# Longer opening phase for the first four user blocks: ten chunks of plain fp32 matmuls, aliased weight and bias buffers, reordered loads, sorts and fusing

A Trainium2 kernel in raw Bass, reviewed for correctness before it was run.

## The reference

~~~python
import numpy as np
import jax
import jax.numpy as jnp
def _softmax(x, axis=-1):
    return jax.nn.softmax(x, axis=axis)
def _gelu(x):
    return jax.nn.gelu(x, approximate=True)
def _silu(x):
    return jax.nn.silu(x)
def _sigmoid(x):
    return jax.nn.sigmoid(x)
def _layernorm(x, axis=-1, eps=1e-05):
    m = jnp.mean(x, axis=axis, keepdims=True)
    v = jnp.var(x, axis=axis, keepdims=True)
    return (x - m) / jnp.sqrt(v + eps)
def _scatter_add(tgt, idx, src, axis=0):
    return tgt.at[idx].add(src)
def _segment_sum(src, seg, n):
    return jax.ops.segment_sum(src, seg, n)
kernel_name = 'mk_rec_standalone_d1_rec_r8_3043a9'
def setup_inputs(seed: int=0):
    np.random.seed(seed)
    _w = jnp.asarray
    def _rec_inputs():
        import jax
        import jax.numpy as jnp
        _rk = jax.random.key(seed)
        r_user_rep = -0.000928989 + 1.00043 * jax.random.normal(jax.random.fold_in(_rk, 1), (1024, 512), jnp.float32)
        r_indices = jnp.stack([jax.random.randint(jax.random.fold_in(jax.random.fold_in(_rk, 2), 0), (1024,), 55, 99965, jnp.int32), jax.random.randint(jax.random.fold_in(jax.random.fold_in(_rk, 2), 1), (1024,), 48, 12496, jnp.int32), jax.random.randint(jax.random.fold_in(jax.random.fold_in(_rk, 2), 2), (1024,), 45, 99915, jnp.int32), jax.random.randint(jax.random.fold_in(jax.random.fold_in(_rk, 2), 3), (1024,), 60, 99946, jnp.int32), jax.random.randint(jax.random.fold_in(jax.random.fold_in(_rk, 2), 4), (1024,), 7, 99948, jnp.int32), jax.random.randint(jax.random.fold_in(jax.random.fold_in(_rk, 2), 5), (1024,), 33, 99999, jnp.int32), jax.random.randint(jax.random.fold_in(jax.random.fold_in(_rk, 2), 6), (1024,), 75, 99987, jnp.int32), jax.random.randint(jax.random.fold_in(jax.random.fold_in(_rk, 2), 7), (1024,), 20, 99950, jnp.int32), jax.random.randint(jax.random.fold_in(jax.random.fold_in(_rk, 2), 8), (1024,), 14, 99970, jnp.int32), jax.random.randint(jax.random.fold_in(jax.random.fold_in(_rk, 2), 9), (1024,), 36, 99989, jnp.int32), jax.random.randint(jax.random.fold_in(jax.random.fold_in(_rk, 2), 10), (1024,), 4, 99993, jnp.int32), jax.random.randint(jax.random.fold_in(jax.random.fold_in(_rk, 2), 11), (1024,), 56, 99973, jnp.int32), jax.random.randint(jax.random.fold_in(jax.random.fold_in(_rk, 2), 12), (1024,), 15, 99974, jnp.int32), jax.random.randint(jax.random.fold_in(jax.random.fold_in(_rk, 2), 13), (1024,), 97, 99986, jnp.int32), jax.random.randint(jax.random.fold_in(jax.random.fold_in(_rk, 2), 14), (1024,), 23, 99998, jnp.int32), jax.random.randint(jax.random.fold_in(jax.random.fold_in(_rk, 2), 15), (1024,), 57, 99994, jnp.int32), jax.random.randint(jax.random.fold_in(jax.random.fold_in(_rk, 2), 16), (1024,), 6, 12495, jnp.int32), jax.random.randint(jax.random.fold_in(jax.random.fold_in(_rk, 2), 17), (1024,), 1, 12469, jnp.int32), jax.random.randint(jax.random.fold_in(jax.random.fold_in(_rk, 2), 18), (1024,), 24, 99879, jnp.int32), jax.random.randint(jax.random.fold_in(jax.random.fold_in(_rk, 2), 19), (1024,), 200, 99973, jnp.int32), jax.random.randint(jax.random.fold_in(jax.random.fold_in(_rk, 2), 20), (1024,), 89, 12495, jnp.int32), jax.random.randint(jax.random.fold_in(jax.random.fold_in(_rk, 2), 21), (1024,), 68, 99881, jnp.int32), jax.random.randint(jax.random.fold_in(jax.random.fold_in(_rk, 2), 22), (1024,), 2, 99901, jnp.int32), jax.random.randint(jax.random.fold_in(jax.random.fold_in(_rk, 2), 23), (1024,), 74, 12479, jnp.int32), jax.random.randint(jax.random.fold_in(jax.random.fold_in(_rk, 2), 24), (1024,), 53, 99950, jnp.int32), jax.random.randint(jax.random.fold_in(jax.random.fold_in(_rk, 2), 25), (1024,), 69, 99982, jnp.int32), jax.random.randint(jax.random.fold_in(jax.random.fold_in(_rk, 2), 26), (1024,), 175, 99910, jnp.int32), jax.random.randint(jax.random.fold_in(jax.random.fold_in(_rk, 2), 27), (1024,), 135, 99953, jnp.int32), jax.random.randint(jax.random.fold_in(jax.random.fold_in(_rk, 2), 28), (1024,), 19, 99994, jnp.int32), jax.random.randint(jax.random.fold_in(jax.random.fold_in(_rk, 2), 29), (1024,), 122, 99955, jnp.int32), jax.random.randint(jax.random.fold_in(jax.random.fold_in(_rk, 2), 30), (1024,), 8, 99927, jnp.int32), jax.random.randint(jax.random.fold_in(jax.random.fold_in(_rk, 2), 31), (1024,), 13, 99979, jnp.int32), jax.random.randint(jax.random.fold_in(jax.random.fold_in(_rk, 2), 32), (1024,), 120, 99930, jnp.int32), jax.random.randint(jax.random.fold_in(jax.random.fold_in(_rk, 2), 33), (1024,), 5, 99972, jnp.int32), jax.random.randint(jax.random.fold_in(jax.random.fold_in(_rk, 2), 34), (1024,), 81, 99879, jnp.int32), jax.random.randint(jax.random.fold_in(jax.random.fold_in(_rk, 2), 35), (1024,), 2, 99958, jnp.int32), jax.random.randint(jax.random.fold_in(jax.random.fold_in(_rk, 2), 36), (1024,), 2, 99998, jnp.int32), jax.random.randint(jax.random.fold_in(jax.random.fold_in(_rk, 2), 37), (1024,), 57, 99983, jnp.int32), jax.random.randint(jax.random.fold_in(jax.random.fold_in(_rk, 2), 38), (1024,), 63, 99987, jnp.int32), jax.random.randint(jax.random.fold_in(jax.random.fold_in(_rk, 2), 39), (1024,), 35, 99956, jnp.int32), jax.random.randint(jax.random.fold_in(jax.random.fold_in(_rk, 2), 40), (1024,), 1, 12490, jnp.int32), jax.random.randint(jax.random.fold_in(jax.random.fold_in(_rk, 2), 41), (1024,), 27, 99969, jnp.int32), jax.random.randint(jax.random.fold_in(jax.random.fold_in(_rk, 2), 42), (1024,), 0, 12495, jnp.int32), jax.random.randint(jax.random.fold_in(jax.random.fold_in(_rk, 2), 43), (1024,), 25, 99926, jnp.int32), jax.random.randint(jax.random.fold_in(jax.random.fold_in(_rk, 2), 44), (1024,), 28, 99839, jnp.int32), jax.random.randint(jax.random.fold_in(jax.random.fold_in(_rk, 2), 45), (1024,), 5, 99986, jnp.int32), jax.random.randint(jax.random.fold_in(jax.random.fold_in(_rk, 2), 46), (1024,), 20, 99986, jnp.int32), jax.random.randint(jax.random.fold_in(jax.random.fold_in(_rk, 2), 47), (1024,), 4, 99981, jnp.int32), jax.random.randint(jax.random.fold_in(jax.random.fold_in(_rk, 2), 48), (1024,), 55, 99954, jnp.int32), jax.random.randint(jax.random.fold_in(jax.random.fold_in(_rk, 2), 49), (1024,), 21, 99978, jnp.int32)], axis=1)
        return (r_user_rep, r_indices)
    r_user_rep, r_indices = _rec_inputs()
    def _L0_rec_setup():
        import jax, jax.numpy as jnp
        import numpy as np
        key = jax.random.key(seed)
        ks = jax.random.split(key, 6)
        B, K, V, H = (256, 50, 12500, 512)
        return {'user_rep': jax.random.normal(ks[0], (B, H), dtype=jnp.float32), 'indices': jax.random.randint(ks[1], (B, K), 0, V, dtype=jnp.int64), 'item_embeddings': jax.random.normal(ks[2], (V, H), dtype=jnp.float32), 'W_fuse': jax.random.normal(ks[3], (2 * H, H), dtype=jnp.float32) * (1.0 / np.sqrt(2 * H)), 'b_fuse': jnp.zeros((H,), dtype=jnp.float32), 'W_proj': jax.random.normal(ks[4], (H, V), dtype=jnp.float32) * (1.0 / np.sqrt(H)), 'b_proj': jnp.zeros((V,), dtype=jnp.float32)}
    _L0_rec_all = _L0_rec_setup()
    _L0_rec_in = {k: v for k, v in _L0_rec_all.items() if k in ('item_embeddings', 'W_fuse', 'b_fuse', 'W_proj', 'b_proj')}
    del _L0_rec_all
    return {'r_user_rep': r_user_rep, 'r_indices': r_indices, 'L0_rec_item_embeddings': _L0_rec_in['item_embeddings'], 'L0_rec_W_fuse': _L0_rec_in['W_fuse'], 'L0_rec_b_fuse': _L0_rec_in['b_fuse'], 'L0_rec_W_proj': _L0_rec_in['W_proj'], 'L0_rec_b_proj': _L0_rec_in['b_proj']}
def reference(r_user_rep, r_indices, L0_rec_item_embeddings, L0_rec_W_fuse, L0_rec_b_fuse, L0_rec_W_proj, L0_rec_b_proj):
    import jax
    import jax.numpy as jnp
    def _L0_rec_ref(user_rep, indices, item_embeddings, W_fuse, b_fuse, W_proj, b_proj):
        import jax, jax.numpy as jnp
        import numpy as np
        retrieved = jnp.mean(item_embeddings[indices], axis=1)
        fused_input = jnp.concatenate([user_rep, retrieved], axis=1)
        fused_rep = fused_input @ W_fuse + b_fuse
        logits = fused_rep @ W_proj + b_proj
        return logits
    y = _L0_rec_ref(r_user_rep, r_indices, L0_rec_item_embeddings, L0_rec_W_fuse, L0_rec_b_fuse, L0_rec_W_proj, L0_rec_b_proj)
    return y
_drawn_inputs = setup_inputs
def setup_inputs(seed=0):
    import zlib
    import numpy as np
    out = dict(_drawn_inputs(seed))
    spreads = {'L0_rec_b_fuse': (0.0, 0.1), 'L0_rec_b_proj': (0.0, 0.1)}
    factors = {}
    for name, (base, spread) in spreads.items():
        noise = np.random.default_rng([zlib.crc32(name.encode()), seed]).standard_normal(out[name].shape)
        drawn = base * np.exp(spread * noise) if base else spread * noise
        out[name] = jnp.asarray(drawn.astype(out[name].dtype))
    for name, factor in factors.items():
        out[name] = (out[name] * factor).astype(out[name].dtype)
    return out
~~~

## The kernel before

This version passed the check below.

~~~python
import concourse.bass as bass
from concourse import mybir
from contextlib import ExitStack
P = 128
USERS, BAG, H, V = 1024, 50, 512, 12500
BLOCKS = USERS // P
KT = H // P
CHUNK = 500
CHUNKS = V // CHUNK
SLOTS = 5
ROUNDS = CHUNKS // SLOTS
GROUP = BLOCKS // 2
BANKS = 5
FAST = 24
RING = 8
LAST = V - 1
ACCS = 2
SUM_STEPS = 2 + FAST + 1
AHEAD = 2
LOAD_AFTER = ((0, 8), (0, 16), (0, 22), (1, 2), (1, 4))
REPLACED = -1.0e9
def program(nc, user_t, indices, items, w_fuse, b_fuse, w_proj, b_proj, out):
    f32, f32r, i32 = mybir.dt.float32, mybir.dt.float32r, mybir.dt.int32
    ALU, ACT, AX = mybir.AluOpType, mybir.ActivationFunctionType, mybir.AxisListType
    w_view = w_proj.rearrange("(t p) n -> p t n", p=P)
    ctx = ExitStack()
    with ctx:
        def sb(name, shape, dt=f32):
            return ctx.enter_context(nc.sbuf_tensor(name, shape, dt))
        def sem(name):
            return ctx.enter_context(nc.semaphore(name))
        chunk_bytes, fused_bytes = KT * CHUNK * 4, KT * USERS * 4
        arena = sb("arena", [P, (SLOTS * chunk_bytes + fused_bytes) // 4])
        at = nc.lookup_mloc(arena).addr
        w_raw = nc.alloc_sbuf_tensor_at("w_raw", [P, SLOTS, KT, CHUNK], f32, offset=at)
        w_lo = nc.alloc_sbuf_tensor_at("w_lo", [P, SLOTS, KT, CHUNK], f32r, offset=at)
        user_part = nc.alloc_sbuf_tensor_at("user_part", [P, KT, USERS], f32, offset=at + SLOTS * chunk_bytes)
        fused_lo = nc.alloc_sbuf_tensor_at("fused_lo", [P, KT, USERS], f32r, offset=at + SLOTS * chunk_bytes)
        w_hi = sb("w_hi", [P, SLOTS, KT, CHUNK], f32r)
        fused_hi = sb("fused_hi", [P, KT, USERS], f32r)
        bias = sb("bias", [P, SLOTS, CHUNK])
        stage = sb("stage", [P, BANKS, CHUNK])
        rows = sb("rows", [P, RING, H])
        spill_row = sb("spill_row", [P, H])
        acc = sb("acc", [P, ACCS, H])
        bag = sb("bag", [P, H])
        mean_t = sb("mean_t", [P, H])
        fused = sb("fused", [P, KT, P])
        wf = sb("wf", [P, 2 * KT, H])
        bf = sb("bf", [P, KT])
        ut = sb("ut", [P, KT, USERS])
        last_row = sb("last_row", [P, H])
        raw_index = sb("raw_index", [P, BLOCKS, BAG], i32)
        wrap = sb("wrap", [P, BLOCKS, BAG])
        key = sb("key", [P, BLOCKS, BAG])
        top = sb("top", [P, BLOCKS, FAST])
        index = sb("index", [P, BLOCKS, FAST], i32)
        mask = sb("mask", [P, BLOCKS, FAST])
        rest_index = sb("rest_index", [P, BLOCKS, BAG], i32)
        rest_mask = sb("rest_mask", [P, BLOCKS, BAG])
        n_last = sb("n_last", [P, BLOCKS])
        now_index = sb("now_index", [P, 2, FAST], i32)
        now_mask = sb("now_mask", [P, FAST])
        spill_index = sb("spill_index", [P, 1], i32)
        spill_mask = sb("spill_mask", [P, 1])
        rest_max = sb("rest_max", [P, 1])
        rest_any = sb("rest_any", [P, 1])
        ones = sb("ones", [P, 1])
        spills = sb("spills", [1, 1], i32)
        ident = sb("ident", [P, P])
        bank = [ctx.enter_context(nc.psum_tensor(f"bank{n}", [P, 512], f32)) for n in range(8)]
        ps_mean, ps_fused, ps_flag = bank[BANKS], bank[BANKS + 1], bank[BANKS + 2]
        index_in, last_in = sem("index_in"), sem("last_in")
        wf_user_in, wf_item_in = sem("wf_user_in"), sem("wf_item_in")
        users_in = [sem("users_in0"), sem("users_in1")]
        w_in = [sem(f"w_in{s}") for s in range(SLOTS)]
        w_hi_done, w_lo_done = sem("w_hi_done"), sem("w_lo_done")
        row_in = [sem(f"row_in{r}") for r in range(RING)]
        sort_step, sorted_blocks = sem("sort_step"), sem("sorted_blocks")
        sum_step = sem("sum_step")
        ident_zeroed, ident_done, ones_done = sem("ident_zeroed"), sem("ident_done"), sem("ones_done")
        rows_zeroed, index_now = sem("rows_zeroed"), sem("index_now")
        rest_flagged, flag_summed, flag_ready = sem("rest_flagged"), sem("flag_summed"), sem("flag_ready")
        fetch_asked, store_asked, spill_closed = sem("fetch_asked"), sem("store_asked"), sem("spill_closed")
        spill_named, spill_in, spill_added = sem("spill_named"), sem("spill_in"), sem("spill_added")
        user_done, user_kept = sem("user_done"), sem("user_kept")
        bag_turned, mean_ready = sem("bag_turned"), sem("mean_ready")
        fuse_done, fused_ready, fused_hi_done, fused_lo_done = (
            sem("fuse_done"), sem("fused_ready"), sem("fused_hi_done"), sem("fused_lo_done"))
        unit_done = sem("unit_done")
        evacuated = [sem(f"evacuated{k}") for k in range(BANKS)]
        stored = [sem(f"stored{k}") for k in range(BANKS)]
        def added(b, n):
            return b * SUM_STEPS + 2 + n
        per_round = SLOTS * GROUP
        def units(j, g):
            return [(g * GROUP + m, j * GROUP + m) for m in range(GROUP)]
        def number(i, u, g):
            return (g * ROUNDS + i) * per_round + u
        def uses(i, u, g):
            return (g * ROUNDS + i) * (per_round // BANKS) + u // BANKS
        def flat(t):
            return t[:, :, :].rearrange("p b k -> p (b k)")
        block = ctx.enter_context(nc.Block())
        @block.sync
        def _(sp):
            def load(slot, chunk_start):
                sp.dma_start(w_raw[:, slot, :, :], w_view[:, :, bass.ds(chunk_start, CHUNK)]).then_inc(w_in[slot], 16)
                sp.dma_start(bias[:, slot, :],
                             b_proj[:, bass.ds(chunk_start, CHUNK)].to_broadcast([P, CHUNK])).then_inc(w_in[slot], 16)
            def load_users(half):
                sp.dma_start(ut[:, :, half * 512:half * 512 + 512],
                             user_t.rearrange("(t p) n -> p t n", p=P)[:, :, half * 512:half * 512 + 512]
                             ).then_inc(users_in[half], 16)
            def store(b, chunk_start, k):
                sp.dma_start(out[b * P:(b + 1) * P, bass.ds(chunk_start, CHUNK)], stage[:, k, :]).then_inc(stored[k], 16)
            sp.dma_start(raw_index[:, :, :], indices.rearrange("(b p) k -> p b k", p=P)).then_inc(index_in, 16)
            wf_view = w_fuse.rearrange("(t p) n -> p t n", p=P)
            sp.dma_start(wf[:, 0:KT, :], wf_view[:, 0:KT, :]).then_inc(wf_user_in, 16)
            load_users(0)
            sp.dma_start(last_row[:, :], items[LAST:V, :].to_broadcast([P, H])).then_inc(last_in, 16)
            with nc.allow_non_contiguous_dma(reason="512 biases, once"):
                sp.dma_start(bf[:, :], b_fuse.rearrange("(t p) -> p t", p=P)).then_inc(wf_user_in, 16)
            sp.wait_ge(sum_step, added(0, 1))
            sp.dma_start(wf[:, KT:2 * KT, :], wf_view[:, KT:2 * KT, :]).then_inc(wf_item_in, 16)
            for slot, (b, rows_added) in enumerate(LOAD_AFTER):
                sp.wait_ge(sum_step, added(b, rows_added))
                load(slot, slot * CHUNK)
            for b in range(GROUP):
                for j in range(SLOTS):
                    sp.wait_ge(evacuated[j], b + 1)
                    store(b, j * CHUNK, j)
                    if b == 0 and j == 0:
                        load_users(1)
                    if b == GROUP - 1 and j < SLOTS - 1:
                        load(j, (SLOTS + j) * CHUNK)
            def body(i, g, then):
                for j in range(SLOTS):
                    slot = (j + SLOTS - 1) % SLOTS
                    if j == 0:
                        load(slot, i * (SLOTS * CHUNK) + slot * CHUNK)
                    elif then is not None:
                        load(slot, then * (SLOTS * CHUNK) + slot * CHUNK)
                    for b, u in units(j, g):
                        sp.wait_ge(evacuated[u % BANKS], uses(i, u, g) + 1)
                        sp.sem_inc(store_asked, 1)
                        store(b, i * (SLOTS * CHUNK) + j * CHUNK, u % BANKS)
            with sp.Fori(1, ROUNDS - 1) as i:
                body(i, 0, i + 1)
            body(ROUNDS - 1, 0, 0)
            with sp.Fori(0, ROUNDS - 1) as i:
                body(i, 1, i + 1)
            body(ROUNDS - 1, 1, None)
            for k in range(BANKS):
                sp.wait_ge(stored[k], 16 * (BLOCKS * CHUNKS // BANKS))
        @block.gpsimd
        def _(pool):
            pool.wait_ge(ident_zeroed, 1)
            pool.affine_select(out=ident[:, :], in_=ident[:, :], compare_op=ALU.not_equal, fill=1.0,
                               base=0, pattern=[[-1, P]], channel_multiplier=1).then_inc(ident_done, 1)
            pool.memset(rows[:, :, :], 0.0).then_inc(rows_zeroed, 1)
            pool.memset(spill_row[:, :], 0.0).then_inc(rows_zeroed, 1)
            pool.wait_ge(rows_zeroed, 2)
            bound = pool.to_reg(LAST - 1)
            def fetch(into, entry, done):
                pool.indirect_dma_start(into, None, items, bass.IndirectOffsetOnAxis(entry, 0),
                                        bounds_check=bound, oob_is_err=False).then_inc(done, 16)
            def fetch_block(b, entries):
                for j in range(FAST):
                    done = j - RING + 3 if j >= RING else j + FAST - RING + 3 - SUM_STEPS
                    if not (isinstance(b, int) and b * SUM_STEPS + done <= 0):
                        pool.wait_ge(sum_step, b * SUM_STEPS + done)
                        pool.sem_inc(fetch_asked, 1)
                    fetch(rows[:, j % RING, :], entries[:, j:j + 1], row_in[j % RING])
                pool.wait_ge(flag_ready, 1)
                spill = pool.value_load(spills[0:1, 0:1], min_val=0, max_val=1)
                with pool.If(spill):
                    with pool.Fori(0, BAG) as c:
                        pool.wait_ge(spill_named, b * BAG + c + 1)
                        pool.sem_inc(fetch_asked, 1)
                        fetch(spill_row[:, :], spill_index[:, 0:1], spill_in)
            pool.wait_ge(sorted_blocks, 1)
            fetch_block(0, index[:, 0, :])
            pool.wait_ge(sorted_blocks, 2)
            fetch_block(1, index[:, 1, :])
            with pool.Fori(1, BLOCKS // 2) as i:
                for half in range(2):
                    b = 2 * i + half
                    pool.tensor_copy(now_index[:, half, :], flat(index)[:, bass.ds(b * FAST, FAST)]).then_inc(index_now, 1)
                    pool.wait_ge(index_now, b - 1)
                    fetch_block(b, now_index[:, half, :])
        @block.scalar
        def _(act):
            def keep_user_part(half):
                for t in range(KT):
                    act.wait_ge(user_done, half * KT + t + 1)
                    nc.scalar.activation(user_part[:, t, half * 512:half * 512 + 512], bank[t][:, :], ACT.Identity,
                                         bias=bf[:, t:t + 1]).then_inc(user_kept, 1)
            def split_hi(slot, use):
                act.wait_ge(w_in[slot], 32 * (use + 1))
                nc.scalar.activation(w_hi[:, slot, :, :], w_raw[:, slot, :, :], ACT.Copy).then_inc(w_hi_done, 1)
            def fuse(b):
                act.wait_ge(bag_turned, b + 1)
                nc.scalar.activation(mean_t[:, :], ps_mean[:, :], ACT.Copy, scale=1.0 / BAG).then_inc(mean_ready, 1)
                act.wait_ge(fused_ready, b + 1)
                nc.scalar.activation(fused_hi[:, :, bass.ds(b * P, P)], fused[:, :, :], ACT.Copy).then_inc(fused_hi_done, 1)
            act.wait_ge(wf_user_in, 32)
            keep_user_part(0)
            split_hi(0, 0)
            for b in range(GROUP):
                fuse(b)
                if b == 0:
                    for slot in range(1, SLOTS):
                        split_hi(slot, 0)
                    keep_user_part(1)
            for slot in range(AHEAD):
                split_hi(slot, 1)
            def body(i, g, ahead=SLOTS):
                for j in range(ahead):
                    split_hi((j + AHEAD) % SLOTS, i + g * ROUNDS + (j + AHEAD) // SLOTS)
                if g == 0:
                    fuse(i + GROUP - 1)
            with act.Fori(1, ROUNDS) as i:
                body(i, 0)
            with act.Fori(0, ROUNDS - 1) as i:
                body(i, 1)
            body(ROUNDS - 1, 1, SLOTS - AHEAD)
        @block.tensor
        def _(pe):
            def user_part_of(half, tiles):
                for t in tiles:
                    if half:
                        pe.wait_ge(evacuated[t], 1)
                    for k in range(KT):
                        mm = nc.tensor.matmul(bank[t][:, :], wf[:, k, t * P:(t + 1) * P],
                                              ut[:, k, half * 512:half * 512 + 512], start=k == 0, stop=k == KT - 1)
                    mm.then_inc(user_done, 1)
            def turn_bag(b):
                pe.wait_ge(sum_step, (b + 1) * SUM_STEPS)
                if not isinstance(b, int) or b:
                    pe.wait_ge(mean_ready, b)
                for t in range(KT):
                    mm = nc.tensor.transpose(ps_mean[:, t * P:(t + 1) * P], bag[:, t * P:(t + 1) * P], ident[:, :])
                mm.then_inc(bag_turned, 1)
            def fuse(b):
                pe.wait_ge(mean_ready, b + 1)
                if not isinstance(b, int) or b:
                    pe.wait_ge(fused_ready, b)
                for t in range(KT):
                    for k in range(KT):
                        mm = nc.tensor.matmul(ps_fused[:, t * P:(t + 1) * P], wf[:, KT + k, t * P:(t + 1) * P],
                                              mean_t[:, k * P:(k + 1) * P], start=k == 0, stop=k == KT - 1)
                mm.then_inc(fuse_done, 1)
            def unit(b, j, k):
                for t in range(KT):
                    hi, lo = fused_hi[:, t, b * P:(b + 1) * P], fused_lo[:, t, b * P:(b + 1) * P]
                    nc.tensor.matmul(bank[k][:, 0:CHUNK], hi, w_hi[:, j, t, :], start=t == 0, stop=False)
                    nc.tensor.matmul(bank[k][:, 0:CHUNK], hi, w_lo[:, j, t, :], start=False, stop=False)
                    mm = nc.tensor.matmul(bank[k][:, 0:CHUNK], lo, w_hi[:, j, t, :], start=False, stop=t == KT - 1)
                mm.then_inc(unit_done, 1)
            pe.wait_ge(wf_user_in, 32)
            pe.wait_ge(users_in[0], 16)
            user_part_of(0, (0, 1))
            pe.wait_ge(rest_flagged, 1)
            pe.wait_ge(ones_done, 1)
            nc.tensor.matmul(ps_flag[0:1, 0:1], rest_any[:, :], ones[:, :], start=True, stop=True).then_inc(flag_summed, 1)
            user_part_of(0, (2, 3))
            pe.wait_ge(ident_done, 1)
            pe.wait_ge(wf_item_in, 16)
            for b in range(GROUP):
                turn_bag(b)
                fuse(b)
                pe.wait_ge(fused_lo_done, b + 1)
                for j in range(SLOTS):
                    if b == 0:
                        pe.wait_ge(w_lo_done, j + 1)
                    else:
                        pe.wait_ge(evacuated[j], b)
                    if b == 1 and j < KT:
                        pe.wait_ge(user_kept, KT + j + 1)
                    unit(b, j, j)
                if b == 0:
                    pe.wait_ge(users_in[1], 16)
                    user_part_of(1, range(KT))
            def body(i, g):
                for j in range(SLOTS):
                    pe.wait_ge(w_lo_done, (i + g * ROUNDS) * SLOTS + j + 1)
                    next_bag = g == 0 and j == SLOTS - 1
                    if next_bag:
                        turn_bag(i + GROUP - 1)
                    for b, u in units(j, g):
                        pe.wait_ge(evacuated[u % BANKS], uses(i, u, g))
                        unit(b, j, u % BANKS)
                        if next_bag and b == 0:
                            fuse(i + GROUP - 1)
            with pe.Fori(1, ROUNDS) as i:
                body(i, 0)
            pe.wait_ge(fused_lo_done, BLOCKS)
            with pe.Fori(0, ROUNDS) as i:
                body(i, 1)
        @block.vector
        def _(dve):
            v = nc.vector
            v.memset(ident[:, :], 0.0).then_inc(ident_zeroed, 1)
            v.memset(ones[:, :], 1.0).then_inc(ones_done, 1)
            steps = [0]
            def step(instruction):
                steps[0] += 1
                instruction.then_inc(sort_step, 1)
                return steps[0]
            def sort(first, end):
                raw, wrapped, keys = raw_index[:, first:end, :], wrap[:, first:end, :], key[:, first:end, :]
                n = step(v.tensor_scalar(wrapped, raw, 0.0, float(V), ALU.is_lt, ALU.mult))
                dve.wait_ge(sort_step, n)
                n = step(v.tensor_tensor(keys, raw, wrapped, ALU.add))
                dve.wait_ge(sort_step, n)
                n = step(v.tensor_scalar(keys, keys, 0.0, float(LAST), ALU.max, ALU.min))
                dve.wait_ge(sort_step, n)
                n = step(v.tensor_scalar(keys, keys, -1.0, None, ALU.mult))
                dve.wait_ge(sort_step, n)
                n = step(v.tensor_scalar(wrapped, keys, -float(LAST), None, ALU.is_equal))
                dve.wait_ge(sort_step, n)
                n = step(v.tensor_reduce(n_last[:, first:end], wrapped, AX.X, ALU.add))
                for e in range(0, FAST, 8):
                    for b in range(first, end):
                        n = step(v.max(top[:, b, e:e + 8], key[:, b, :]))
                    dve.wait_ge(sort_step, n)
                    for b in range(first, end):
                        n = step(v.match_replace(key[:, b, :], top[:, b, e:e + 8], key[:, b, :], REPLACED))
                    dve.wait_ge(sort_step, n)
                tops = top[:, first:end, :]
                v.tensor_scalar(index[:, first:end, :], tops, -1.0, None, ALU.mult).then_inc(sorted_blocks, 1)
                step(v.tensor_scalar(mask[:, first:end, :], tops, -float(LAST), None, ALU.is_gt))
                step(v.tensor_scalar(rest_index[:, first:end, :], keys, -1.0, None, ALU.mult))
                n = step(v.tensor_scalar(rest_mask[:, first:end, :], keys, -float(LAST), None, ALU.is_gt))
                return n
            def sum_start(b):
                if not isinstance(b, int) or b:
                    dve.wait_ge(sum_step, b * SUM_STEPS)
                v.tensor_copy(now_mask[:, :], flat(mask)[:, bass.ds(b * FAST, FAST)]).then_inc(sum_step, 1)
                v.tensor_scalar(acc[:, 0, :], last_row[:, :], n_last[:, bass.ds(b, 1)], None, ALU.mult).then_inc(sum_step, 1)
            def add_row(b, j):
                dve.wait_ge(sum_step, b * SUM_STEPS + 2 + max(0, j - 1))
                dve.wait_ge(row_in[j % RING], 16 * (b * (FAST // RING) + j // RING + 1))
                part, row, m = acc[:, j % ACCS, :], rows[:, j % RING, :], now_mask[:, j:j + 1]
                if j == 1:
                    v.tensor_scalar(part, row, m, None, ALU.mult).then_inc(sum_step, 1)
                else:
                    v.scalar_tensor_tensor(part, row, m, part, ALU.mult, ALU.add).then_inc(sum_step, 1)
            def sum_end(b, spill):
                done = b * SUM_STEPS + 2 + FAST
                with dve.If(spill):
                    with dve.Fori(0, BAG) as c:
                        dve.wait_ge(sum_step, done)
                        before = 3 * (b * BAG + c) + 1
                        dve.wait_ge(spill_added, before)
                        v.tensor_copy(spill_mask[:, :], flat(rest_mask)[:, bass.ds(b * BAG + c, 1)]).then_inc(spill_added, 1)
                        v.tensor_copy(spill_index[:, :], flat(rest_index)[:, bass.ds(b * BAG + c, 1)]).then_inc(spill_named, 1)
                        dve.wait_ge(spill_in, 16 * (b * BAG + c + 1))
                        dve.wait_ge(spill_added, before + 1)
                        v.scalar_tensor_tensor(acc[:, 0, :], spill_row[:, :], spill_mask[:, :], acc[:, 0, :],
                                               ALU.mult, ALU.add).then_inc(spill_added, 2)
                    dve.wait_ge(spill_added, 3 * (b + 1) * BAG + 1)
                    dve.sem_inc(spill_closed, 1)
                dve.wait_ge(sum_step, done)
                if not isinstance(b, int) or b:
                    dve.wait_ge(bag_turned, b)
                v.tensor_tensor(bag[:, :], acc[:, 0, :], acc[:, 1, :], ALU.add).then_inc(sum_step, 1)
            def fuse_add(b):
                dve.wait_ge(fuse_done, b + 1)
                if not isinstance(b, int) or b:
                    dve.wait_ge(fused_hi_done, b)
                    dve.wait_ge(fused_lo_done, b)
                v.tensor_tensor(fused[:, :, :], ps_fused[:, :].rearrange("p (t u) -> p t u", t=KT),
                                user_part[:, :, bass.ds(b * P, P)], ALU.add).then_inc(fused_ready, 1)
            def fuse_lo(b):
                dve.wait_ge(fused_hi_done, b + 1)
                v.tensor_tensor(fused_lo[:, :, bass.ds(b * P, P)], fused[:, :, :],
                                fused_hi[:, :, bass.ds(b * P, P)].bitcast(f32), ALU.subtract).then_inc(fused_lo_done, 1)
            def split_lo(slot, use):
                dve.wait_ge(w_hi_done, use * SLOTS + slot + 1)
                v.tensor_tensor(w_lo[:, slot, :, :], w_raw[:, slot, :, :],
                                w_hi[:, slot, :, :].bitcast(f32), ALU.subtract).then_inc(w_lo_done, 1)
            def evacuate(unit_number, use, slot, k):
                dve.wait_ge(unit_done, unit_number + 1)
                if not isinstance(use, int) or use:
                    dve.wait_ge(stored[k], 16 * use)
                v.tensor_tensor(stage[:, k, :], bank[k][:, 0:CHUNK], bias[:, slot, :], ALU.add).then_inc(evacuated[k], 1)
            dve.sem_inc(spill_added, 1)
            dve.wait_ge(index_in, 16)
            dve.wait_ge(sort_step, sort(0, 1))
            dve.wait_ge(sort_step, sort(1, BLOCKS))
            v.tensor_reduce(rest_any[:, :], rest_mask[:, :, :], AX.XY, ALU.max).then_inc(rest_flagged, 1)
            dve.wait_ge(last_in, 16)
            sum_start(0)
            for j in range(FAST // 2):
                add_row(0, j)
            dve.wait_ge(flag_summed, 1)
            v.tensor_scalar(spills[0:1, 0:1], ps_flag[0:1, 0:1], 1.0, None, ALU.min).then_inc(flag_ready, 1)
            dve.wait_ge(flag_ready, 1)
            spill = dve.value_load(spills[0:1, 0:1], min_val=0, max_val=1)
            for j in range(FAST // 2, FAST):
                add_row(0, j)
            sum_end(0, spill)
            split_lo(0, 0)
            dve.wait_ge(user_kept, KT)
            early = FAST - SLOTS * (FAST // (SLOTS + 1))
            for b in range(GROUP):
                more = b + 1 < GROUP
                if more:
                    sum_start(b + 1)
                    for r in range(early):
                        add_row(b + 1, r)
                fuse_add(b)
                fuse_lo(b)
                for j in range(SLOTS):
                    if b == 0 and j + 1 < SLOTS:
                        split_lo(j + 1, 0)
                    if more:
                        for r in range(FAST // (SLOTS + 1)):
                            add_row(b + 1, early + j * (FAST // (SLOTS + 1)) + r)
                    if not more and j == SLOTS - 2:
                        split_lo(0, 1)
                    evacuate(number(0, b * SLOTS + j, 0), b, j, j)
                if more:
                    sum_end(b + 1, spill)
            for slot in range(1, AHEAD):
                split_lo(slot, 1)
            def body(i, g, ahead=SLOTS):
                b, per = i + GROUP - 1, FAST // (SLOTS - 1)
                for j in range(SLOTS):
                    if j < ahead:
                        split_lo((j + AHEAD) % SLOTS, i + g * ROUNDS + (j + AHEAD) // SLOTS)
                    if g == 0 and j < SLOTS - 1:
                        if j == 0:
                            sum_start(b)
                        for r in range(j * per, (j + 1) * per):
                            add_row(b, r)
                        if j == SLOTS - 2:
                            sum_end(b, spill)
                    for m, (_, u) in enumerate(units(j, g)):
                        evacuate(number(i, u, g), uses(i, u, g), j, u % BANKS)
                        if g == 0 and j == SLOTS - 1 and m == 1:
                            fuse_add(b)
                        if g == 0 and j == SLOTS - 1 and m == 2:
                            fuse_lo(b)
            dve.wait_ge(user_kept, 2 * KT)
            with dve.Fori(1, ROUNDS) as i:
                body(i, 0)
            with dve.Fori(0, ROUNDS - 1) as i:
                body(i, 1)
            body(ROUNDS - 1, 1, SLOTS - AHEAD)
def kernel(r_user_rep, r_indices, L0_rec_item_embeddings, L0_rec_W_fuse, L0_rec_b_fuse, L0_rec_W_proj, L0_rec_b_proj):
    import numpy as np
    import concourse.bacc as bacc
    from concourse.bass_utils import run_bass_kernel_spmd
    nc = bacc.Bacc("TRN2", target_bir_lowering=False, num_devices=1)
    given = {
        "user_t": np.ascontiguousarray(np.asarray(r_user_rep).T),
        "indices": np.ascontiguousarray(r_indices),
        "items": np.ascontiguousarray(L0_rec_item_embeddings),
        "w_fuse": np.ascontiguousarray(L0_rec_W_fuse),
        "b_fuse": np.ascontiguousarray(L0_rec_b_fuse),
        "w_proj": np.ascontiguousarray(L0_rec_W_proj),
        "b_proj": np.ascontiguousarray(L0_rec_b_proj).reshape(1, V),
    }
    args = [nc.dram_tensor(name, a.shape, mybir.dt.from_np(a.dtype), kind="ExternalInput").ap()
            for name, a in given.items()]
    out = nc.dram_tensor("out", (USERS, V), mybir.dt.float32, kind="ExternalOutput").ap()
    program(nc, *args, out)
    got = run_bass_kernel_spmd(nc, [given], core_ids=[0])
    return got.results[0]["out"]
~~~

## The change

The opening phase now covers ten vocabulary chunks per user block instead of five, so more projection work is available while the embedding rows of the next block are still being gathered. It multiplies the unsplit `fused` by raw fp32 weights, which removes the hi/lo split from the critical start. The second five chunks are parked in the memory that later holds `w_hi`, and their biases in the memory of `ut`. `fused` becomes double-buffered, block 4 is prepared inside the opening, and the looped rounds begin at `FIRST = 2`.

~~~diff
--- before.py
+++ after.py
@@ -9,16 +9,20 @@
 CHUNKS = V // CHUNK
 SLOTS = 5
 ROUNDS = CHUNKS // SLOTS
 GROUP = BLOCKS // 2
+START = 2 * SLOTS
+FIRST = START // SLOTS
 BANKS = 5
 FAST = 24
 RING = 8
 LAST = V - 1
 ACCS = 2
 SUM_STEPS = 2 + FAST + 1
 AHEAD = 2
-LOAD_AFTER = ((0, 8), (0, 16), (0, 22), (1, 2), (1, 4))
+START_ORDER = [half * SLOTS + s for s in range(SLOTS) for half in range(2)]
+LOAD_AFTER = ((0, 8), (0, 16), (0, 20), (0, 24), (1, 3), (1, 6), (1, 9), (1, 12), (1, 15), (1, 18))
+PER_UNIT = 3
 REPLACED = -1.0e9
 def program(nc, user_t, indices, items, w_fuse, b_fuse, w_proj, b_proj, out):
     f32, f32r, i32 = mybir.dt.float32, mybir.dt.float32r, mybir.dt.int32
     ALU, ACT, AX = mybir.AluOpType, mybir.ActivationFunctionType, mybir.AxisListType
@@ -35,21 +39,25 @@
         w_raw = nc.alloc_sbuf_tensor_at("w_raw", [P, SLOTS, KT, CHUNK], f32, offset=at)
         w_lo = nc.alloc_sbuf_tensor_at("w_lo", [P, SLOTS, KT, CHUNK], f32r, offset=at)
         user_part = nc.alloc_sbuf_tensor_at("user_part", [P, KT, USERS], f32, offset=at + SLOTS * chunk_bytes)
         fused_lo = nc.alloc_sbuf_tensor_at("fused_lo", [P, KT, USERS], f32r, offset=at + SLOTS * chunk_bytes)
-        w_hi = sb("w_hi", [P, SLOTS, KT, CHUNK], f32r)
+        w_hi_arena = sb("w_hi_arena", [P, SLOTS * chunk_bytes // 4])
+        at_hi = nc.lookup_mloc(w_hi_arena).addr
+        w_late = nc.alloc_sbuf_tensor_at("w_late", [P, SLOTS, KT, CHUNK], f32, offset=at_hi)
+        w_hi = nc.alloc_sbuf_tensor_at("w_hi", [P, SLOTS, KT, CHUNK], f32r, offset=at_hi)
         fused_hi = sb("fused_hi", [P, KT, USERS], f32r)
         bias = sb("bias", [P, SLOTS, CHUNK])
         stage = sb("stage", [P, BANKS, CHUNK])
         rows = sb("rows", [P, RING, H])
         spill_row = sb("spill_row", [P, H])
         acc = sb("acc", [P, ACCS, H])
         bag = sb("bag", [P, H])
         mean_t = sb("mean_t", [P, H])
-        fused = sb("fused", [P, KT, P])
+        fused = sb("fused", [P, 2, KT, P])
         wf = sb("wf", [P, 2 * KT, H])
         bf = sb("bf", [P, KT])
         ut = sb("ut", [P, KT, USERS])
+        late_bias = nc.alloc_sbuf_tensor_at("late_bias", [P, SLOTS, CHUNK], f32, offset=nc.lookup_mloc(ut).addr)
         last_row = sb("last_row", [P, H])
         raw_index = sb("raw_index", [P, BLOCKS, BAG], i32)
         wrap = sb("wrap", [P, BLOCKS, BAG])
         key = sb("key", [P, BLOCKS, BAG])
@@ -73,8 +81,9 @@
         index_in, last_in = sem("index_in"), sem("last_in")
         wf_user_in, wf_item_in = sem("wf_user_in"), sem("wf_item_in")
         users_in = [sem("users_in0"), sem("users_in1")]
         w_in = [sem(f"w_in{s}") for s in range(SLOTS)]
+        w_late_in = [sem(f"w_late_in{s}") for s in range(SLOTS)]
         w_hi_done, w_lo_done = sem("w_hi_done"), sem("w_lo_done")
         row_in = [sem(f"row_in{r}") for r in range(RING)]
         sort_step, sorted_blocks = sem("sort_step"), sem("sorted_blocks")
         sum_step = sem("sum_step")
@@ -96,8 +105,10 @@
         def units(j, g):
             return [(g * GROUP + m, j * GROUP + m) for m in range(GROUP)]
         def number(i, u, g):
             return (g * ROUNDS + i) * per_round + u
+        def splits(i, g):
+            return i + ROUNDS - FIRST if g else i - FIRST
         def uses(i, u, g):
             return (g * ROUNDS + i) * (per_round // BANKS) + u // BANKS
         def flat(t):
             return t[:, :, :].rearrange("p b k -> p (b k)")
@@ -107,8 +118,15 @@
             def load(slot, chunk_start):
                 sp.dma_start(w_raw[:, slot, :, :], w_view[:, :, bass.ds(chunk_start, CHUNK)]).then_inc(w_in[slot], 16)
                 sp.dma_start(bias[:, slot, :],
                              b_proj[:, bass.ds(chunk_start, CHUNK)].to_broadcast([P, CHUNK])).then_inc(w_in[slot], 16)
+            def load_late(slot):
+                sp.dma_start(w_late[:, slot, :, :],
+                             w_view[:, :, (SLOTS + slot) * CHUNK:(SLOTS + slot + 1) * CHUNK]).then_inc(w_late_in[slot], 16)
+                sp.wait_ge(user_done, 2 * KT)
+                sp.dma_start(late_bias[:, slot, :],
+                             b_proj[:, (SLOTS + slot) * CHUNK:(SLOTS + slot + 1) * CHUNK].to_broadcast([P, CHUNK])
+                             ).then_inc(w_late_in[slot], 16)
             def load_users(half):
                 sp.dma_start(ut[:, :, half * 512:half * 512 + 512],
                              user_t.rearrange("(t p) n -> p t n", p=P)[:, :, half * 512:half * 512 + 512]
                              ).then_inc(users_in[half], 16)
@@ -120,21 +138,28 @@
             load_users(0)
             sp.dma_start(last_row[:, :], items[LAST:V, :].to_broadcast([P, H])).then_inc(last_in, 16)
             with nc.allow_non_contiguous_dma(reason="512 biases, once"):
                 sp.dma_start(bf[:, :], b_fuse.rearrange("(t p) -> p t", p=P)).then_inc(wf_user_in, 16)
+            load_users(1)
             sp.wait_ge(sum_step, added(0, 1))
             sp.dma_start(wf[:, KT:2 * KT, :], wf_view[:, KT:2 * KT, :]).then_inc(wf_item_in, 16)
-            for slot, (b, rows_added) in enumerate(LOAD_AFTER):
-                sp.wait_ge(sum_step, added(b, rows_added))
-                load(slot, slot * CHUNK)
+            def load_start(n):
+                sp.wait_ge(sum_step, added(*LOAD_AFTER[n]))
+                half, slot = divmod(START_ORDER[n], SLOTS)
+                if half:
+                    load_late(slot)
+                else:
+                    load(slot, slot * CHUNK)
+            for n in range(SLOTS):
+                load_start(n)
             for b in range(GROUP):
-                for j in range(SLOTS):
-                    sp.wait_ge(evacuated[j], b + 1)
-                    store(b, j * CHUNK, j)
-                    if b == 0 and j == 0:
-                        load_users(1)
-                    if b == GROUP - 1 and j < SLOTS - 1:
-                        load(j, (SLOTS + j) * CHUNK)
+                for n, chunk in enumerate(START_ORDER):
+                    sp.wait_ge(evacuated[n % BANKS], uses(0, b * START + n, 0) + 1)
+                    store(b, chunk * CHUNK, n % BANKS)
+                    if b == 0 and SLOTS + n < START:
+                        load_start(SLOTS + n)
+                    if b == GROUP - 1 and n % 2 and n < START - 1:
+                        load(n // 2, (START + n // 2) * CHUNK)
             def body(i, g, then):
                 for j in range(SLOTS):
                     slot = (j + SLOTS - 1) % SLOTS
                     if j == 0:
@@ -144,9 +169,9 @@
                     for b, u in units(j, g):
                         sp.wait_ge(evacuated[u % BANKS], uses(i, u, g) + 1)
                         sp.sem_inc(store_asked, 1)
                         store(b, i * (SLOTS * CHUNK) + j * CHUNK, u % BANKS)
-            with sp.Fori(1, ROUNDS - 1) as i:
+            with sp.Fori(FIRST, ROUNDS - 1) as i:
                 body(i, 0, i + 1)
             body(ROUNDS - 1, 0, 0)
             with sp.Fori(0, ROUNDS - 1) as i:
                 body(i, 1, i + 1)
@@ -182,8 +207,9 @@
             pool.wait_ge(sorted_blocks, 1)
             fetch_block(0, index[:, 0, :])
             pool.wait_ge(sorted_blocks, 2)
             fetch_block(1, index[:, 1, :])
+            pool.wait_ge(sorted_blocks, 3)
             with pool.Fori(1, BLOCKS // 2) as i:
                 for half in range(2):
                     b = 2 * i + half
                     pool.tensor_copy(now_index[:, half, :], flat(index)[:, bass.ds(b * FAST, FAST)]).then_inc(index_now, 1)
@@ -195,33 +221,31 @@
                 for t in range(KT):
                     act.wait_ge(user_done, half * KT + t + 1)
                     nc.scalar.activation(user_part[:, t, half * 512:half * 512 + 512], bank[t][:, :], ACT.Identity,
                                          bias=bf[:, t:t + 1]).then_inc(user_kept, 1)
-            def split_hi(slot, use):
-                act.wait_ge(w_in[slot], 32 * (use + 1))
+            def split_hi(slot, split):
+                act.wait_ge(w_in[slot], 32 * (split + 2))
                 nc.scalar.activation(w_hi[:, slot, :, :], w_raw[:, slot, :, :], ACT.Copy).then_inc(w_hi_done, 1)
-            def fuse(b):
+            def fuse(b, buffer):
                 act.wait_ge(bag_turned, b + 1)
                 nc.scalar.activation(mean_t[:, :], ps_mean[:, :], ACT.Copy, scale=1.0 / BAG).then_inc(mean_ready, 1)
                 act.wait_ge(fused_ready, b + 1)
-                nc.scalar.activation(fused_hi[:, :, bass.ds(b * P, P)], fused[:, :, :], ACT.Copy).then_inc(fused_hi_done, 1)
+                nc.scalar.activation(fused_hi[:, :, bass.ds(b * P, P)], fused[:, buffer, :, :], ACT.Copy).then_inc(fused_hi_done, 1)
             act.wait_ge(wf_user_in, 32)
             keep_user_part(0)
+            keep_user_part(1)
+            for b in range(GROUP):
+                fuse(b, b % 2)
             split_hi(0, 0)
-            for b in range(GROUP):
-                fuse(b)
-                if b == 0:
-                    for slot in range(1, SLOTS):
-                        split_hi(slot, 0)
-                    keep_user_part(1)
-            for slot in range(AHEAD):
-                split_hi(slot, 1)
+            fuse(GROUP, GROUP % 2)
+            for slot in range(1, AHEAD):
+                split_hi(slot, 0)
             def body(i, g, ahead=SLOTS):
                 for j in range(ahead):
-                    split_hi((j + AHEAD) % SLOTS, i + g * ROUNDS + (j + AHEAD) // SLOTS)
+                    split_hi((j + AHEAD) % SLOTS, splits(i, g) + (j + AHEAD) // SLOTS)
                 if g == 0:
-                    fuse(i + GROUP - 1)
-            with act.Fori(1, ROUNDS) as i:
+                    fuse(i + BLOCKS - ROUNDS, 0)
+            with act.Fori(FIRST, ROUNDS) as i:
                 body(i, 0)
             with act.Fori(0, ROUNDS - 1) as i:
                 body(i, 1)
             body(ROUNDS - 1, 1, SLOTS - AHEAD)
@@ -229,9 +253,9 @@
         def _(pe):
             def user_part_of(half, tiles):
                 for t in tiles:
                     if half:
-                        pe.wait_ge(evacuated[t], 1)
+                        pe.wait_ge(user_kept, t + 1)
                     for k in range(KT):
                         mm = nc.tensor.matmul(bank[t][:, :], wf[:, k, t * P:(t + 1) * P],
                                               ut[:, k, half * 512:half * 512 + 512], start=k == 0, stop=k == KT - 1)
                     mm.then_inc(user_done, 1)
@@ -250,8 +274,15 @@
                     for k in range(KT):
                         mm = nc.tensor.matmul(ps_fused[:, t * P:(t + 1) * P], wf[:, KT + k, t * P:(t + 1) * P],
                                               mean_t[:, k * P:(k + 1) * P], start=k == 0, stop=k == KT - 1)
                 mm.then_inc(fuse_done, 1)
+            def start_unit(b, chunk, k):
+                half, slot = divmod(chunk, SLOTS)
+                weights = w_late if half else w_raw
+                for t in range(KT):
+                    mm = nc.tensor.matmul(bank[k][:, 0:CHUNK], fused[:, b % 2, t, :], weights[:, slot, t, :],
+                                          start=t == 0, stop=t == KT - 1)
+                mm.then_inc(unit_done, 1)
             def unit(b, j, k):
                 for t in range(KT):
                     hi, lo = fused_hi[:, t, b * P:(b + 1) * P], fused_lo[:, t, b * P:(b + 1) * P]
                     nc.tensor.matmul(bank[k][:, 0:CHUNK], hi, w_hi[:, j, t, :], start=t == 0, stop=False)
@@ -264,37 +295,41 @@
             pe.wait_ge(rest_flagged, 1)
             pe.wait_ge(ones_done, 1)
             nc.tensor.matmul(ps_flag[0:1, 0:1], rest_any[:, :], ones[:, :], start=True, stop=True).then_inc(flag_summed, 1)
             user_part_of(0, (2, 3))
+            pe.wait_ge(users_in[1], 16)
+            user_part_of(1, range(KT))
             pe.wait_ge(ident_done, 1)
             pe.wait_ge(wf_item_in, 16)
+            turn_bag(0)
+            fuse(0)
             for b in range(GROUP):
-                turn_bag(b)
-                fuse(b)
-                pe.wait_ge(fused_lo_done, b + 1)
-                for j in range(SLOTS):
+                pe.wait_ge(fused_ready, b + 1)
+                for n, chunk in enumerate(START_ORDER):
+                    k = n % BANKS
                     if b == 0:
-                        pe.wait_ge(w_lo_done, j + 1)
-                    else:
-                        pe.wait_ge(evacuated[j], b)
-                    if b == 1 and j < KT:
-                        pe.wait_ge(user_kept, KT + j + 1)
-                    unit(b, j, j)
-                if b == 0:
-                    pe.wait_ge(users_in[1], 16)
-                    user_part_of(1, range(KT))
+                        half, slot = divmod(chunk, SLOTS)
+                        pe.wait_ge((w_late_in if half else w_in)[slot], 32)
+                    if b or n >= BANKS:
+                        pe.wait_ge(evacuated[k], uses(0, b * START + n, 0))
+                    if n == START - 2:
+                        turn_bag(b + 1)
+                    if n == START - 1:
+                        fuse(b + 1)
+                    start_unit(b, chunk, k)
             def body(i, g):
                 for j in range(SLOTS):
-                    pe.wait_ge(w_lo_done, (i + g * ROUNDS) * SLOTS + j + 1)
+                    pe.wait_ge(w_lo_done, splits(i, g) * SLOTS + j + 1)
                     next_bag = g == 0 and j == SLOTS - 1
                     if next_bag:
-                        turn_bag(i + GROUP - 1)
+                        turn_bag(i + BLOCKS - ROUNDS)
                     for b, u in units(j, g):
                         pe.wait_ge(evacuated[u % BANKS], uses(i, u, g))
                         unit(b, j, u % BANKS)
                         if next_bag and b == 0:
-                            fuse(i + GROUP - 1)
-            with pe.Fori(1, ROUNDS) as i:
+                            fuse(i + BLOCKS - ROUNDS)
+            pe.wait_ge(fused_lo_done, GROUP)
+            with pe.Fori(FIRST, ROUNDS) as i:
                 body(i, 0)
             pe.wait_ge(fused_lo_done, BLOCKS)
             with pe.Fori(0, ROUNDS) as i:
                 body(i, 1)
@@ -365,88 +400,88 @@
                 dve.wait_ge(sum_step, done)
                 if not isinstance(b, int) or b:
                     dve.wait_ge(bag_turned, b)
                 v.tensor_tensor(bag[:, :], acc[:, 0, :], acc[:, 1, :], ALU.add).then_inc(sum_step, 1)
-            def fuse_add(b):
+            def fuse_add(b, buffer):
                 dve.wait_ge(fuse_done, b + 1)
                 if not isinstance(b, int) or b:
                     dve.wait_ge(fused_hi_done, b)
                     dve.wait_ge(fused_lo_done, b)
-                v.tensor_tensor(fused[:, :, :], ps_fused[:, :].rearrange("p (t u) -> p t u", t=KT),
+                v.tensor_tensor(fused[:, buffer, :, :], ps_fused[:, :].rearrange("p (t u) -> p t u", t=KT),
                                 user_part[:, :, bass.ds(b * P, P)], ALU.add).then_inc(fused_ready, 1)
-            def fuse_lo(b):
+            def fuse_lo(b, buffer):
                 dve.wait_ge(fused_hi_done, b + 1)
-                v.tensor_tensor(fused_lo[:, :, bass.ds(b * P, P)], fused[:, :, :],
+                v.tensor_tensor(fused_lo[:, :, bass.ds(b * P, P)], fused[:, buffer, :, :],
                                 fused_hi[:, :, bass.ds(b * P, P)].bitcast(f32), ALU.subtract).then_inc(fused_lo_done, 1)
-            def split_lo(slot, use):
-                dve.wait_ge(w_hi_done, use * SLOTS + slot + 1)
+            def split_lo(slot, split):
+                dve.wait_ge(w_hi_done, split * SLOTS + slot + 1)
                 v.tensor_tensor(w_lo[:, slot, :, :], w_raw[:, slot, :, :],
                                 w_hi[:, slot, :, :].bitcast(f32), ALU.subtract).then_inc(w_lo_done, 1)
-            def evacuate(unit_number, use, slot, k):
+            def evacuate(unit_number, use, biases, k):
                 dve.wait_ge(unit_done, unit_number + 1)
                 if not isinstance(use, int) or use:
                     dve.wait_ge(stored[k], 16 * use)
-                v.tensor_tensor(stage[:, k, :], bank[k][:, 0:CHUNK], bias[:, slot, :], ALU.add).then_inc(evacuated[k], 1)
+                v.tensor_tensor(stage[:, k, :], bank[k][:, 0:CHUNK], biases, ALU.add).then_inc(evacuated[k], 1)
             dve.sem_inc(spill_added, 1)
             dve.wait_ge(index_in, 16)
             dve.wait_ge(sort_step, sort(0, 1))
-            dve.wait_ge(sort_step, sort(1, BLOCKS))
-            v.tensor_reduce(rest_any[:, :], rest_mask[:, :, :], AX.XY, ALU.max).then_inc(rest_flagged, 1)
+            dve.wait_ge(sort_step, sort(1, BLOCKS // 2))
             dve.wait_ge(last_in, 16)
             sum_start(0)
-            for j in range(FAST // 2):
+            for j in range(RING):
+                add_row(0, j)
+            dve.wait_ge(sort_step, sort(BLOCKS // 2, BLOCKS))
+            v.tensor_reduce(rest_any[:, :], rest_mask[:, :, :], AX.XY, ALU.max).then_inc(rest_flagged, 1)
+            for j in range(RING, 2 * RING):
                 add_row(0, j)
             dve.wait_ge(flag_summed, 1)
             v.tensor_scalar(spills[0:1, 0:1], ps_flag[0:1, 0:1], 1.0, None, ALU.min).then_inc(flag_ready, 1)
             dve.wait_ge(flag_ready, 1)
             spill = dve.value_load(spills[0:1, 0:1], min_val=0, max_val=1)
-            for j in range(FAST // 2, FAST):
+            for j in range(2 * RING, FAST):
                 add_row(0, j)
             sum_end(0, spill)
-            split_lo(0, 0)
-            dve.wait_ge(user_kept, KT)
-            early = FAST - SLOTS * (FAST // (SLOTS + 1))
+            dve.wait_ge(user_kept, 2 * KT)
+            fuse_add(0, 0)
             for b in range(GROUP):
-                more = b + 1 < GROUP
-                if more:
-                    sum_start(b + 1)
-                    for r in range(early):
+                rows_left = iter(range(FAST))
+                sum_start(b + 1)
+                for n, chunk in enumerate(START_ORDER):
+                    for _, r in zip(range(PER_UNIT), rows_left):
                         add_row(b + 1, r)
-                fuse_add(b)
-                fuse_lo(b)
-                for j in range(SLOTS):
-                    if b == 0 and j + 1 < SLOTS:
-                        split_lo(j + 1, 0)
-                    if more:
-                        for r in range(FAST // (SLOTS + 1)):
-                            add_row(b + 1, early + j * (FAST // (SLOTS + 1)) + r)
-                    if not more and j == SLOTS - 2:
-                        split_lo(0, 1)
-                    evacuate(number(0, b * SLOTS + j, 0), b, j, j)
-                if more:
-                    sum_end(b + 1, spill)
+                        if r == FAST - 1:
+                            sum_end(b + 1, spill)
+                    if n == START - 1:
+                        fuse_add(b + 1, (b + 1) % 2)
+                    half, slot = divmod(chunk, SLOTS)
+                    unit_number = b * START + n
+                    evacuate(unit_number, uses(0, unit_number, 0), (late_bias if half else bias)[:, slot, :], n % BANKS)
+                    if n == 0:
+                        fuse_lo(b, b % 2)
+                    if b == GROUP - 1 and n == START - 2:
+                        split_lo(0, 0)
+            fuse_lo(GROUP, GROUP % 2)
             for slot in range(1, AHEAD):
-                split_lo(slot, 1)
+                split_lo(slot, 0)
             def body(i, g, ahead=SLOTS):
-                b, per = i + GROUP - 1, FAST // (SLOTS - 1)
+                b, per = i + BLOCKS - ROUNDS, FAST // (SLOTS - 1)
                 for j in range(SLOTS):
                     if j < ahead:
-                        split_lo((j + AHEAD) % SLOTS, i + g * ROUNDS + (j + AHEAD) // SLOTS)
+                        split_lo((j + AHEAD) % SLOTS, splits(i, g) + (j + AHEAD) // SLOTS)
                     if g == 0 and j < SLOTS - 1:
                         if j == 0:
                             sum_start(b)
                         for r in range(j * per, (j + 1) * per):
                             add_row(b, r)
                         if j == SLOTS - 2:
                             sum_end(b, spill)
                     for m, (_, u) in enumerate(units(j, g)):
-                        evacuate(number(i, u, g), uses(i, u, g), j, u % BANKS)
+                        evacuate(number(i, u, g), uses(i, u, g), bias[:, j, :], u % BANKS)
                         if g == 0 and j == SLOTS - 1 and m == 1:
-                            fuse_add(b)
+                            fuse_add(b, 0)
                         if g == 0 and j == SLOTS - 1 and m == 2:
-                            fuse_lo(b)
-            dve.wait_ge(user_kept, 2 * KT)
-            with dve.Fori(1, ROUNDS) as i:
+                            fuse_lo(b, 0)
+            with dve.Fori(FIRST, ROUNDS) as i:
                 body(i, 0)
             with dve.Fori(0, ROUNDS - 1) as i:
                 body(i, 1)
             body(ROUNDS - 1, 1, SLOTS - AHEAD)
~~~

## The check

The check is the build for the chip, then a run in the instruction-level simulator with its race detector on. The run must end, and the outputs must be finite and agree with the reference within bounds. The ways it can end:

A. it passes
B. a data race: two accesses to the same memory (SBUF, PSUM or DRAM) that nothing orders, a PSUM bank conflict among them
C. a semaphore race: a wait that different increments can meet, or an increment or clear that is not ordered with a wait and can change what the wait sees
D. deadlock or hang: instructions wait on each other for ever, whether the build finds the cycle, the simulator stops, or the run times out
E. NaN or inf turns up in an output or on the way
F. wrong values: finite, but they differ from the reference by more than the check allows
G. a read of memory that was never written or still holds another tile's data, or an access out of bounds
H. the build refuses the kernel: no space, an operand or instruction that the hardware rules do not allow, or a check of the builder such as low-precision accumulation
I. the chip stops the program with an error

## The review, before the run

**`w_late` over `w_hi` (least trusted).** SP writes `w_late`, PE reads it for blocks 0 to 3, and ACT then overwrites it in `split_hi(slot, 0)`. ACT waits for `w_in[slot] >= 32 * (split + 2)`, which is 64.
- That second load is issued at `b == GROUP - 1`, odd `n`, slot `n // 2`.
- `START_ORDER` is 0,5,1,6,2,7,3,8,4,9, so `n = 2s+1` is the last reader of slot `s` in both halves. SP has just waited for its evacuation.
- Slot 4 is loaded at `j == 0` of `body(2)`, after `n = 9` of block 3. Every slot is ordered.

**`late_bias` over `ut`.** It takes 10000 of 16384 bytes. `sp.wait_ge(user_done, 2 * KT)` precedes the write, and PE reaches 8 only after both halves of `ut` have been loaded and read. DVE reads `late_bias` after `unit_done`, and PE had waited for `w_late_in[slot] >= 32`, which takes both DMAs.

**Banks 0–3.** `user_part_of(1)` waits for `user_kept >= t + 1`. The first start units on these banks have no evacuation wait. They do wait for `fused_ready >= 1`, and DVE waited for `user_kept >= 8` before `fuse_add(0, 0)`.

**`fused` buffers.** `fuse_add(b+1)` overwrites the buffer of block `b-1`. DVE has evacuated all of that block's units and waits for `fused_hi_done` and `fused_lo_done` at `b+1`. Block 4 uses buffer 0, and so do blocks 5 to 7, which PE reads only through `fused_hi` and `fused_lo`.

**`user_part` and `fused_lo`.** Both halves of `user_part` are complete before the first `fuse_lo`. Each `fuse_lo(b)` follows `fuse_add(b)` through `fused_ready` and `fused_hi_done`.

**Counts.**
- Opening units are numbered 0 to 39 and uses run 0 to 7. `number(2, u, 0)` starts at 40 and `uses(2, u, 0)` at 8.
- Stores per bank are 8 + 12 + 20 = 40, which matches the final wait of 640.
- Splits run 0 to 7. The last wait on `w_in` is 288, and there are nine loads of 32 per slot.
- `splits(0, 1)` is 3, following three looped rounds. `w_hi_done` rises in the order DVE expects.
- Blocks 0 to 4 are fused in the opening and `i + 3` gives 5 to 7 in the loop.

**Rows.** `zip(range(PER_UNIT), rows_left)` puts the range first, so no row is dropped when it ends. Eight steps of three give 24 rows, and `sum_end(b + 1)` falls at `n = 7`. PE turns that bag at `n = 8`.

**Deadlock.**
- `load_start(5 + n)` waits for `6 + 3n` rows of block 1. DVE adds them in step `n + 1`, before that step's evacuation. The load is needed only by unit `5 + n`.
- `load_start(4)` needs three rows, added before the first evacuation.
- The `user_done` wait in `load_start(1)` depends on PE, ACT and the flag matmul, none of which needs a later SP load.
- At the end of the opening, `split_lo(0, 0)` needs `split_hi(0, 0)`. That needs the load issued at `n = 1` of block 3, long before DVE blocks.
- `fuse(4)` on ACT follows that split, and nothing the split needs waits on `fuse(4)`.

**Split sort.** `sorted_blocks` now reaches 3. Pool waits for 2 before block 1 and for 3 before its loop. `rest_any` is taken after the last sort's `sort_step` wait, and `flag_ready` still precedes Pool's spill test.

**Space.** The tensors sum to about 209.6 KB per partition. The Trainium skill's SBUF page gives about 208 KiB usable (212992 bytes), so the extra 2 KB of `fused` fits with roughly 3 KB left.

**Operands and numerics.** The 500-column fp32 outputs stay inside one bank. Plain fp32 matmuls were already used for the user part. An f32r tensor aliased over f32 data was already accepted for `w_lo` over `w_raw`. Unsplit fp32 should be no less accurate than the three-product scheme.

The aliasing of `w_late` with `w_hi` deserves the least trust, because it is ordered through SP's evacuation waits and a DMA completion. The earlier version ordered the reuse of `w_hi` in the same way.

Chances: A 89%, B 4%, C 1%, D 2%, E 0.5%, F 1%, G 0.5%, H 1.5%, I 0.5%.

Forecast: A

## The result

The version passed the check.

## Which parts matter

Each of these was run through the same check:

- the change without its part at lines 111 to 186 (from `def load_users(half):`) of the kernel before: was refused by the build ("IndexError: index 5 for dimension 1 is out of range [0, 5) for [128, 5, 4, 500]. Note bass does not support negative indexing. /   line 490, in kernel: program(nc, *args, out) /   line 116, in program: @block.sync")

## Why

The passing run settles the verdict. It does not show which lines were needed, so the reasons below come from the code.

**`w_late` and `w_hi` share bytes.** PE reads `w_late` in all four opening blocks, then ACT writes `w_hi` there.
- ACT waits with `act.wait_ge(w_in[slot], 32 * (split + 2))`, which is 64 for split 0.
- The opening load gives the first 32. The next 32 come from `load(n // 2, (START + n // 2) * CHUNK)`, issued for block 3 at odd `n`.
- `START_ORDER` pairs chunk `s` with chunk `5 + s`, so `n = 2s + 1` is the last unit to read slot `s` in either buffer. SP has just waited for that unit's evacuation.
- Slot 4 is loaded at the start of `body(2)`, after `n = 9`.
- With `split + 1`, the opening load alone would meet the wait. ACT could then overwrite slot 0 while block 3 still reads it (not run).

**`late_bias` lies over `ut`.** `sp.wait_ge(user_done, 2 * KT)` holds the DMA until all eight user matmul groups have read `ut`. The gather count before the first of them, 16 rows of block 0, does not order PE's reads of `ut`. Without the wait, that first DMA and PE would be unordered (not run).

**Banks 0 to 3.** The first start units carry no evacuation wait. Their order comes through DVE: `dve.wait_ge(user_kept, 2 * KT)` precedes `fuse_add(0, 0)`, and PE waits for `fused_ready`. ACT has therefore finished reading the user results in those banks.

**The two `fused` buffers.** `fuse_add(b + 1, (b + 1) % 2)` overwrites block `b - 1`. DVE has by then evacuated every unit of that block. The waits on `fused_hi_done` and `fused_lo_done` at `b + 1` close the other two readers.

**Counts.**
- The opening makes 40 units, 8 per bank, and `uses(2, u, 0)` starts at 8. The three remaining rounds of the first group add 12 per bank and the second group adds 20. That is 40 stores, or the final 640.
- Each slot has nine `w_in` loads. One feeds the opening and eight feed splits 0 to 7, whose last wait is 288.

**Gather rows.** `zip(range(PER_UNIT), rows_left)` stops on the range before it draws another row. With the arguments swapped, rows 3 and 7 would be lost. Row 8 would then wait for seven added rows with six added, and DVE would hang (not run).

**Order of loads and sums.** `load_start(5 + n)` waits for `6 + 3n` rows of block 1. DVE adds them at step `n + 1`, before that step's evacuation, while the load is first needed at unit `5 + n`. No circle forms.

**The run with a part left out.** Without the part at lines 111 to 186 the build stopped with "index 5 for dimension 1 is out of range [0, 5) for [128, 5, 4, 500]". The older SP loop uses its position in `LOAD_AFTER` as the slot. That table now has ten entries, so its sixth would ask for slot 5 of a five-slot buffer. The new `divmod(START_ORDER[n], SLOTS)` keeps the slot below five.

This shows that the longer table and the new SP code belong together. The program was refused before it ran, so it says nothing about the new waits, the aliasing or the numerics. No run drops a single wait, so whether each one is needed, or also covered by another path, stays open.

## On a chip

The pass shows order and values in the simulator for the inputs it ran. Speed, and whether the longer opening really hides the gathers, remain open because no chip run or timing is shown. The count waits on DMA completion agree with the Trainium skill's page "DMA: Bandwidth & Descriptors", by which only the full count means the data has landed: each `w_in` wait takes the full 32 of both DMAs.

## The review in hindsight

The forecast of A was right. The deciding step was the work on `w_late` over `w_hi`: the review turned `32 * (split + 2)` into 64, found the load that supplies the second 32, and listed `START_ORDER` to show that `n = 2s+1` is the last reader of slot `s` in both halves. It then gave slot 4, the exception, its own line.

It also counted units, stores and splits across the seam between opening and loops, where `uses(2, u, 0)` must begin at 8. It placed SP's row-count waits against the DVE step that meets them, which closed one possible deadlock.

The review did not spell out that the ten-entry `LOAD_AFTER` depends on the new slot arithmetic, the one dependence the partial run exposed. That is no error, since the complete change has both. No real flaw shows in its argument.

## What to carry to other kernels

When a buffer is given a second life over another tensor's bytes, find the last reader of each slot, then the exact semaphore value the new writer waits for, and check that an earlier load cannot already supply that value. When an opening phase grows, recount units, loads and splits at the point where the loops take over. When a schedule table gets longer, check every loop that uses its position as an index: here the older loop, left with the longer table, was refused for slot 5 of 5.
